# A change to a kernel

A Trainium2 kernel in raw Bass. Each change is traced through the code before it is run; then its result is given, and at the end why.

## The inputs

From the reference program:

~~~python
kernel_name = 'mk_dlrm_tower_d1_rec_r8_039e06'
~~~

The reference program's inputs, by name, type and shape:

~~~text
dense_ctx: float32 [512, 16]
ids: int32 [512, 32]
tbl_0: float32 [125000, 64]
tbl_1: float32 [1000, 64]
tbl_2: float32 [1250, 64]
tbl_3: float32 [125000, 64]
tbl_4: float32 [12500, 64]
tbl_5: float32 [1000, 64]
tbl_6: float32 [1000, 64]
tbl_7: float32 [1250, 64]
tbl_8: float32 [12500, 64]
tbl_9: float32 [1250, 64]
tbl_10: float32 [1250, 64]
tbl_11: float32 [125000, 64]
tbl_12: float32 [1250, 64]
tbl_13: float32 [1250, 64]
tbl_14: float32 [1000, 64]
tbl_15: float32 [1250, 64]
tbl_16: float32 [12500, 64]
tbl_17: float32 [1000, 64]
tbl_18: float32 [1000, 64]
tbl_19: float32 [1250, 64]
tbl_20: float32 [1000, 64]
tbl_21: float32 [12500, 64]
tbl_22: float32 [1250, 64]
tbl_23: float32 [12500, 64]
tbl_24: float32 [12500, 64]
tbl_25: float32 [1250, 64]
tbl_26: float32 [1250, 64]
tbl_27: float32 [1000, 64]
tbl_28: float32 [12500, 64]
tbl_29: float32 [1250, 64]
tbl_30: float32 [1250, 64]
tbl_31: float32 [1000, 64]
W_top1: float32 [272, 512]
b_top1: float32 [512]
W_top2: float32 [512, 256]
b_top2: float32 [256]
W_top3: float32 [256, 1]
L0_rec_W0: float32 [128, 1024]
L0_rec_b0: float32 [128]
L0_rec_W1: float32 [128, 4096]
L0_rec_b1: float32 [128]
~~~

## The kernel

This version passes the check below.

~~~python
from contextlib import ExitStack
import numpy as np
import concourse.bass as bass
from concourse import mybir
B, F, DE, H = 512, 32, 64, 128
P = 128
NC = B // P
HF = F // 2
NS = HF // 2
NX = HF * HF
NBK = 2 * NS
BW = HF + 4
NP = NBK * BW
NQ = 4
CW = NP // NQ
TB = HF + 1
NT = NBK // NQ * TB
NN = NT + 1
BP = P // 2
KB = 4
NK = BP // KB
NJ = NK // 2
KP = 2 * KB
XW = HF + NS
PPS = 2
F1, F2 = 512, 256
DC = 16
NG = 8
NDT = (NN + 3) // 4
NE = 9
VORDER = [*[("near", m) for m in range(HF)], *[("cross", m) for m in range(HF, F)],
          *[("near", m) for m in range(HF, F)], *[("cross", m) for m in range(HF)]]
XPAIR = {0: 0, 2: 1, 4: 2, 6: 3}
TURN = ((8, 4), (20, 5), (23, 6), (26, 7))
def coefficient_groups(j):
    return range(NE + 2 * j, min(NE + 2 * j + 2, NDT))
def bank_uses():
    uses = [("x", 0, g) for g in range(NG - 1)] + [("d", 0, n) for n in range(NE)] + [("x", 0, NG - 1)]
    for c in range(NC):
        for j in range(NJ):
            if c == 0:
                uses += [("d", 0, n) for n in coefficient_groups(j)]
            else:
                uses += [(layer, c - 1, 0) for layer, at in (("h1", 1), ("h2", 4), ("y", 7)) if at == j]
            if c < NC - 1 and j in XPAIR:
                uses.append(("x", c + 1, XPAIR[j]))
        if c < NC - 1:
            uses += [("x", c + 1, g) for _, g in TURN]
    return uses
def build(nc, ids, tables, near_a, near_b, cross_a, cross_b, w1t, w0z, b0, b1, ctxt, wt1, bt1, wt2, bt2, wt3, out):
    f32, i32 = mybir.dt.float32, mybir.dt.int32
    ALU, ACT = mybir.AluOpType, mybir.ActivationFunctionType
    with ExitStack() as ctx:
        def sb(name, shape, dt=f32):
            return ctx.enter_context(nc.sbuf_tensor(name, shape, dt))
        def sem(name):
            return ctx.enter_context(nc.semaphore(name))
        xt_n, u_n = BP * 2 * XW, CW * P
        U_AT = 2 * xt_n
        D_AT = U_AT + u_n
        MAIN_N = U_AT + 2 * u_n
        main = sb("main", [P, MAIN_N])
        XT = main[:, 0:U_AT].rearrange("p (c b m) -> p c b m", c=2, m=2 * XW)
        U = main[:, U_AT:MAIN_N].rearrange("p (c n h b) -> p c n h b", c=2, h=2, b=BP)
        W1T = main[:, U_AT:U_AT + F * H].rearrange("p (m o) -> p m o", m=F)
        near_at = U_AT + F * H
        NEAR, NEAR_B = [main[:, near_at + i * NQ * NN:near_at + (i + 1) * NQ * NN].rearrange("p (q n) -> p q n", q=NQ)
                        for i in range(2)]
        cross_at = near_at + 2 * NQ * NN
        CROSS, CROSS_B = [main[:, cross_at + i * NX:cross_at + (i + 1) * NX] for i in range(2)]
        assert cross_at + 2 * NX <= D_AT and NN <= CW
        D = main[:, D_AT:D_AT + NN * P].rearrange("p (n q m) -> p n q m", q=NQ, m=F)
        coef = sb("coef", [P, NN * H])
        DT = coef[:, :].rearrange("p (n o) -> p n o", o=H)
        FX = coef[:, 0:F * NX].rearrange("p (m n) -> p m n", m=F)
        def in_main(at, dims):
            return bass.AP(main[:, 0:1].tensor, at, [[MAIN_N, P]] + dims)
        def in_fx(at, dims):
            return bass.AP(coef[:, 0:1].tensor, at, [[NN * H, P]] + dims)
        PP = sb("PP", [P, PPS, KP, NP])
        W0Z = sb("W0Z", [P, 8, H])
        ZT = sb("ZT", [P, 2, P])
        XG = sb("XG", [P, F + 1, DE])
        WT1, WT1C, WT2 = sb("WT1", [P, 2, F1]), sb("WT1C", [DC, F1]), sb("WT2", [P, 4, F2])
        H1, H2, Y = sb("H1", [P, 4, P]), sb("H2", [P, 2, P]), sb("Y", [1, B])
        CTX = sb("CTX", [DC, B])
        ident = sb("ident", [P, P])
        idx = sb("idx", [P, NC, F], i32)
        b0s, b1s = sb("b0s", [P, 1]), sb("b1s", [P, 1])
        b64 = sb("b64", [P, 2])
        bt1s, bt2s, wt3s = sb("bt1s", [P, 4]), sb("bt2s", [P, 2]), sb("wt3s", [P, 2])
        psum = ctx.enter_context(nc.psum_tensor("psum", [P, 8, 512], f32))
        bank = [psum[:, i, :] for i in range(8)]
        ids_in, cross_in, near_in, small_in = sem("ids_in"), sem("cross_in"), sem("near_in"), sem("small_in")
        w1_in = [sem(f"w1_in{i}") for i in range(4)]
        w0z_in, mlp_in = sem("w0z_in"), sem("mlp_in")
        id_zero, id_done = sem("id_zero"), sem("id_done")
        gathered = [sem(f"gathered{i}") for i in range(NQ)]
        zeroed = sem("zeroed")
        cross_sum, near_sum, b_sum = sem("cross_sum"), sem("near_sum"), sem("b_sum")
        v_mm, v_ev = sem("v_mm"), sem("v_ev")
        moved = sem("moved")
        dt_mm = sem("dt_mm")
        pair_act, pair_dve = sem("pair_act"), sem("pair_dve")
        x_mm = sem("x_mm")
        xt_full, wrapped = sem("xt_full"), sem("wrapped")
        pp_ready, e_ready = sem("pp_ready"), sem("e_ready")
        t_mm, u_ev = sem("t_mm"), sem("u_ev")
        z_mm, z_ev = sem("z_mm"), sem("z_ev")
        h1_mm, h1_ev, h2_mm, h2_ev = sem("h1_mm"), sem("h1_ev"), sem("h2_mm"), sem("h2_ev")
        y_mm, y_ev, out_done = sem("y_mm"), sem("y_ev"), sem("out_done")
        pair_uses = bank_uses()
        pair_bank, pair_out, counts = {}, {}, {pair_act: 0, pair_dve: 0}
        for i, use in enumerate(pair_uses):
            by = pair_dve if use[0] == "d" and use[2] % 2 and use[2] < NE else pair_act
            counts[by] += 1
            pair_bank[use] = 4 + i % 2
            pair_out[use] = by, counts[by]
        pair_before = dict(zip(pair_uses[2:], pair_uses))
        def coefficient_slot(n):
            return coef[:, 4 * n * H:min(4 * n + 4, NN) * H]
        block = ctx.enter_context(nc.Block())
        @block.sync
        def _(sp):
            sp.dma_start(idx[:, :, :], ids).then_inc(ids_in, 16)
            for i in range(4):
                sp.dma_start(W1T[:, 8 * i:8 * i + 8, :], w1t[:, 8 * i:8 * i + 8, :]).then_inc(w1_in[i], 16)
                if i == 1:
                    sp.dma_start(CROSS, cross_a).then_inc(cross_in, 16)
                    sp.dma_start(CROSS_B, cross_b).then_inc(cross_in, 16)
            sp.dma_start(W0Z[:, :, :], w0z).then_inc(w0z_in, 16)
            sp.dma_start(WT1[:, :, :], wt1[0:2 * P, :].rearrange("(k p) n -> p k n", p=P)).then_inc(mlp_in, 16)
            sp.dma_start(WT1C[:, :], wt1[2 * P:, :]).then_inc(mlp_in, 16)
            sp.dma_start(WT2[:, :, :], wt2.rearrange("(k p) n -> p k n", p=P)).then_inc(mlp_in, 16)
            sp.wait_ge(y_ev, 1)
            sp.dma_start(out.rearrange("b o -> o b"), Y[:, :]).then_inc(out_done, 16)
            sp.wait_ge(out_done, 16)
        @block.gpsimd
        def _(pool):
            pool.memset(ident[:, :], 0.0).then_inc(id_zero, 1)
            pool.wait_ge(id_zero, 1)
            pool.affine_select(out=ident[:, :], in_=ident[:, :], compare_op=ALU.not_equal, fill=1.0, base=0,
                               pattern=[[-1, P]], channel_multiplier=1).then_inc(id_done, 1)
            pool.wait_ge(ids_in, 16)
            for c in range(NC):
                if c:
                    pool.wait_ge(wrapped, c)
                for f in range(F):
                    if c and f % 8 == 0:
                        pool.wait_ge(gathered[f // 8], 128 * c)
                    if c and f % 4 == 0:
                        pool.wait_ge(x_mm, NG * (c - 1) + f // 4 + 1)
                    pool.indirect_dma_start(
                        out=XG[:, f, :], out_offset=None, in_=tables[f],
                        in_offset=bass.IndirectOffsetOnAxis(ap=idx[:, c, f:f + 1], axis=0),
                    ).then_inc(gathered[f // 8], 16)
        @block.vector
        def _(dve):
            v = nc.vector
            ends = PP[:, :, :, :].rearrange("p s b (n w) -> p (s b) n w", w=BW)
            v.memset(ends[:, :, 0:1, BW - 1], 1.0).then_inc(zeroed, 1)
            v.memset(ends[:, :, 1:NBK, BW - 1], 0.0).then_inc(zeroed, 1)
            v.memset(NEAR[:, 1:NQ, NT:NN], 0.0).then_inc(zeroed, 1)
            dve.wait_ge(near_in, 48)
            for q, n in ((0, HF), (1, 0)):
                v.tensor_tensor(NEAR[:, q::2, n:NT], NEAR[:, q::2, n:NT], NEAR_B[:, q::2, n:NT], ALU.add).then_inc(near_sum, 1)
            dve.wait_ge(cross_in, 32)
            v.tensor_tensor(CROSS, CROSS, CROSS_B, ALU.add).then_inc(cross_sum, 1)
            dve.wait_ge(small_in, 96)
            v.tensor_scalar_mul(b64[:, 0:1], b0s[:, :], float(DE)).then_inc(b_sum, 1)
            v.tensor_scalar_mul(b64[:, 1:2], b1s[:, :], float(DE)).then_inc(b_sum, 1)
            def move(half, second):
                m0, base = (0, HF * NX) if half else (HF, 0)
                turn = 1 if half else -1
                for s in range(1 if second else 0, NS + 1):
                    if s == NS:
                        parts = (0, 4), (4, NS)
                    else:
                        cut = HF - s if half else s
                        parts = (0, cut), (cut, HF)
                    for j0, j1 in parts:
                        if j1 == j0:
                            continue
                        if s == NS:
                            q, n, step = 2 * half + j0 // 4, HF, TB
                        else:
                            q, n, step = 2 * half + s // 4, s % 4 * TB + j0, 1
                        d = in_main(D_AT + n * P + q * F + m0, [[step * P, j1 - j0], [1, HF]])
                        other = (j0 + turn * s) % HF
                        off = base + (other * NX + j0 * HF if second else j0 * NX + other * HF)
                        last = v.tensor_tensor(d, d, in_fx(off, [[NX + HF, j1 - j0], [1, HF]]), ALU.add)
                        if (s, j1) == (NS, NS):
                            last.then_inc(moved, 1)
                        yield
            def moves(half):
                yield from move(half, False)
                dve.wait_ge(moved, 3 - 2 * half)
                yield from move(half, True)
            def wrap_field(c):
                dve.wait_ge(gathered[0], 128 * (c + 1))
                v.tensor_copy(XG[:, F, :], XG[:, 0, :]).then_inc(wrapped, 1)
            def coefficients_out(n):
                if pair_out["d", 0, n][0] is pair_dve:
                    dve.wait_ge(dt_mm, n + 1)
                    slot = coefficient_slot(n)
                    v.tensor_copy(slot, bank[pair_bank["d", 0, n]][:, 0:slot.shape[1]]).then_inc(pair_dve, 1)
            dve.wait_ge(v_ev, F)
            for _ in moves(1):
                pass
            wrap_field(0)
            dve.wait_ge(v_ev, 2 * F)
            for _ in moves(0):
                pass
            for n in range(NE):
                coefficients_out(n)
            def repeat(c):
                dve.wait_ge(*pair_out["x", c, NG - 1])
                at = (c % 2) * xt_n
                v.tensor_copy(in_main(at, [[2 * XW, BP], [NS + F, 2], [1, NS]]),
                              in_main(at + HF, [[2 * XW, BP], [NS, 2], [1, NS]])).then_inc(xt_full, 1)
                dve.wait_ge(xt_full, c + 1)
            def products(c, j):
                n = NJ * c + j
                if n >= PPS:
                    dve.wait_ge(t_mm, 2 * (n - PPS + 1))
                pp = PP[:, n % PPS].rearrange("p b (s w) -> p b s w", w=BW)
                x0 = (c % 2) * xt_n + KP * j * 2 * XW + NS
                for g in range(2):
                    at = x0 + g * HF
                    v.tensor_tensor(pp[:, :, g * NS:(g + 1) * NS, 0:HF],
                                    in_main(at, [[2 * XW, KP], [0, NS], [1, HF]]),
                                    in_main(at, [[2 * XW, KP], [2 * g - 1, NS], [1, HF]]), ALU.mult)
                x = XT[:, c % 2, KP * j:KP * j + KP, NS:NS + F].rearrange("p b (g m) -> p b g m", g=2)
                v.tensor_tensor(pp[:, :, :, HF].rearrange("p b (g m) -> p b g m", g=2),
                                x[:, :, :, 0:NS], x[:, :, :, NS:HF], ALU.mult).then_inc(pp_ready, 1)
            for c in range(NC):
                repeat(c)
                for j in range(NJ):
                    products(c, j)
                    if j == NJ - 3 and c < NC - 1:
                        wrap_field(c + 1)
            for k in (1, 3):
                dve.wait_ge(h1_mm, 4 * (NC - 1) + k + 1)
                v.tensor_scalar(H1[:, k, :], bank[k][:, 0:P], bt1s[:, k:k + 1], 0.0, ALU.add, ALU.max).then_inc(h1_ev, 1)
            dve.wait_ge(h2_mm, 2 * NC)
            v.tensor_scalar(H2[:, 1, :], bank[5][:, 0:P], bt2s[:, 1:2], 0.0, ALU.add, ALU.max).then_inc(h2_ev, 1)
        @block.scalar
        def _(act):
            a = nc.scalar
            def copy(dst, src):
                return a.activation(dst, src, ACT.Copy)
            for dst, src in ((NEAR[:, :, 0:NT], near_a), (NEAR_B[:, :, 0:NT], near_b), (NEAR[:, 0, NT:NN], b0)):
                act.dma_start(dst, src).then_inc(near_in, 16)
            for dst, src in ((b0s[:, :], b0), (b1s[:, :], b1), (bt1s[:, :], bt1), (bt2s[:, :], bt2),
                             (wt3s[:, :], wt3), (CTX[:, :], ctxt)):
                act.dma_start(dst, src).then_inc(small_in, 16)
            for n, (what, m) in enumerate(VORDER):
                act.wait_ge(v_mm, n + 1)
                src = bank[n % 4]
                if what == "near":
                    copy(D[:, :, :, m].rearrange("p n q -> p q n"),
                         src[:, 0:NQ * NN].rearrange("p (q n) -> p q n", q=NQ)).then_inc(v_ev, 1)
                elif m < HF:
                    copy(FX[:, m, :], src[:, 0:NX]).then_inc(v_ev, 1)
                else:
                    copy(FX[:, m, :].rearrange("p (j a) -> p a j", a=HF),
                         src[:, 0:NX].rearrange("p (a j) -> p a j", a=HF)).then_inc(v_ev, 1)
            def dt_out(n):
                if pair_out["d", 0, n][0] is pair_act:
                    act.wait_ge(dt_mm, n + 1)
                    slot = coefficient_slot(n)
                    copy(slot, bank[pair_bank["d", 0, n]][:, 0:slot.shape[1]]).then_inc(pair_act, 1)
            def x_out(c, g):
                act.wait_ge(x_mm, NG * c + g + 1)
                src = bank[pair_bank["x", c, g]].rearrange("p (m b) -> p b m", m=4)
                xt = XT[:, c % 2]
                at = NS + 4 * g
                copy(xt[0:64, :, at:at + 4], src[0:64, 0:BP, :])
                n = 4 if g < NG - 1 else 3
                last = copy(xt[64:128, :, at + 1:at + 1 + n], src[64:128, BP:P, 0:n])
                if n == 3:
                    last = copy(xt[64:128, :, NS:NS + 1], src[64:128, BP:P, 3:4])
                last.then_inc(pair_act, 1)
            def e_columns(n):
                c, j = divmod(n, NJ)
                act.wait_ge(*pair_out["x", c, NG - 1])
                if n >= PPS:
                    act.wait_ge(t_mm, 2 * (n - PPS + 1))
                copy(PP[:, n % PPS].rearrange("p b (s w) -> p b s w", w=BW)[:, :, :, HF + 1:HF + 3],
                     XT[:, c % 2, KP * j:KP * j + KP, NS:NS + F].rearrange("p b (s w) -> p b s w", w=2)).then_inc(e_ready, 1)
            for g in range(NG - 1):
                x_out(0, g)
            for n in range(NE):
                dt_out(n)
            x_out(0, NG - 1)
            e_columns(0)
            e_columns(1)
            act.wait_ge(b_sum, 2)
            def moments_out(c, k):
                n = NK * c + k
                act.wait_ge(t_mm, n + 1)
                if c == 1 and k == 0:
                    act.wait_ge(dt_mm, NDT)
                if c >= 2 and k == 0:
                    act.wait_ge(z_mm, c - 1)
                copy(U[:, c % 2, :, :, KB * k:KB * k + KB].rearrange("p n h i -> p h n i"),
                     psum[:, 2 * (n % 2):2 * (n % 2) + 2, 0:KB * CW].rearrange("p h (i n) -> p h n i", i=KB)).then_inc(u_ev, 1)
            def z_out(c):
                act.wait_ge(z_mm, c + 1)
                a.activation(ZT[:, 1, :], bank[6][:, 0:P], ACT.Identity, bias=b64[:, 1:2]).then_inc(z_ev, 1)
                a.activation(ZT[:, 0, :], bank[7][:, 0:P], ACT.Identity, bias=b64[:, 0:1]).then_inc(z_ev, 1)
            def layer_out(c, j):
                if j == 1:
                    act.wait_ge(h1_mm, 4 * (c + 1))
                    for k in range(4):
                        last = a.activation(H1[:, k, :], bank[pair_bank["h1", c, 0]][:, k * P:k * P + P], ACT.Relu,
                                            bias=bt1s[:, k:k + 1])
                elif j == 4:
                    act.wait_ge(h2_mm, 2 * (c + 1))
                    for n in range(2):
                        last = a.activation(H2[:, n, :], bank[pair_bank["h2", c, 0]][:, n * P:n * P + P], ACT.Relu,
                                            bias=bt2s[:, n:n + 1])
                elif j == 7:
                    act.wait_ge(y_mm, c + 1)
                    last = copy(Y[:, P * c:P * c + P], bank[pair_bank["y", c, 0]][0:1, 0:P])
                else:
                    return
                last.then_inc(pair_act, 1)
            for c in range(NC):
                for j in range(NJ):
                    moments_out(c, 2 * j)
                    moments_out(c, 2 * j + 1)
                    if j < NJ - 2:
                        e_columns(NJ * c + j + 2)
                    if c == 0:
                        for n in coefficient_groups(j):
                            dt_out(n)
                    else:
                        layer_out(c - 1, j)
                    if c < NC - 1 and j in XPAIR:
                        x_out(c + 1, XPAIR[j])
                if c < NC - 1:
                    for _, g in TURN:
                        x_out(c + 1, g)
                    e_columns(NJ * (c + 1))
                    e_columns(NJ * (c + 1) + 1)
                z_out(c)
            for k in (0, 2):
                act.wait_ge(h1_mm, 4 * (NC - 1) + k + 1)
                a.activation(H1[:, k, :], bank[k][:, 0:P], ACT.Relu, bias=bt1s[:, k:k + 1]).then_inc(h1_ev, 1)
            act.wait_ge(h2_mm, 2 * (NC - 1) + 1)
            a.activation(H2[:, 0, :], bank[4][:, 0:P], ACT.Relu, bias=bt2s[:, 0:1]).then_inc(h2_ev, 1)
            act.wait_ge(y_mm, NC)
            copy(Y[:, B - P:B], bank[6][0:1, 0:P]).then_inc(y_ev, 1)
        @block.tensor
        def _(pe):
            mm, transpose = nc.tensor.matmul, nc.tensor.transpose
            for n, (what, m) in enumerate(VORDER):
                if n == 0:
                    pe.wait_ge(near_sum, 2)
                    pe.wait_ge(zeroed, 3)
                if n == HF:
                    pe.wait_ge(cross_sum, 1)
                if n < F and m % 8 == 0:
                    pe.wait_ge(w1_in[m // 8], 16)
                if n >= 4:
                    pe.wait_ge(v_ev, n - 3)
                pairs = CROSS if what == "cross" else NEAR.rearrange("p q n -> p (q n)")
                mm(bank[n % 4][:, 0:pairs.shape[1]], W1T[:, m, :], pairs, start=True, stop=True).then_inc(v_mm, 1)
            def coefficients(n):
                pe.wait_ge(*pair_out[pair_before["d", 0, n]])
                if n == 0:
                    pe.wait_ge(moved, 4)
                to = bank[pair_bank["d", 0, n]]
                for i in range(min(4, NN - 4 * n)):
                    last = transpose(to[:, i * P:(i + 1) * P], D[:, 4 * n + i].rearrange("p q m -> p (q m)"), ident[:, :])
                last.then_inc(dt_mm, 1)
            def x_group(c, g):
                if g == 0:
                    pe.wait_ge(gathered[0], 128 * (c + 1))
                if g % 2 and g < 7:
                    pe.wait_ge(gathered[g // 2 + 1], 128 * (c + 1))
                if g == 7:
                    pe.wait_ge(wrapped, c + 1)
                if (use := ("x", c, g)) in pair_before:
                    pe.wait_ge(*pair_out[pair_before[use]])
                for i in range(4):
                    last = transpose(bank[pair_bank[use]][:, i * P:(i + 1) * P],
                                     XG[:, 4 * g + i:4 * g + i + 2, :].rearrange("p f d -> p (f d)"), ident[:, :])
                last.then_inc(x_mm, 1)
            pe.wait_ge(id_done, 1)
            for g in range(NG - 1):
                x_group(0, g)
            for n in range(NE):
                coefficients(n)
            x_group(0, NG - 1)
            def moments(c, k):
                n = NK * c + k
                if k % 2 == 0:
                    pe.wait_ge(pp_ready, n // 2 + 1)
                    pe.wait_ge(e_ready, n // 2 + 1)
                if n == 0:
                    pe.wait_ge(v_ev, 2 * F)
                if n >= 2:
                    pe.wait_ge(u_ev, n - 1)
                for i in range(KB):
                    for q in range(NQ):
                        for h in range(2):
                            lo = BP * h
                            last = mm(bank[2 * (n % 2) + h][F * q:F * q + F, i * CW:i * CW + CW],
                                      XT[lo:lo + BP, c % 2, KB * k + i, NS:NS + F],
                                      PP[lo:lo + BP, n // 2 % PPS, k % 2 * KB + i, q * CW:q * CW + CW], start=True, stop=True)
                last.then_inc(t_mm, 1)
            def contract(c):
                if c:
                    pe.wait_ge(z_ev, 2 * c)
                z1, z0 = bank[6][:, 0:P], bank[7][:, 0:P]
                pe.wait_ge(u_ev, NK * (c + 1))
                if c == 0:
                    pe.wait_ge(w0z_in, 16)
                for n in range(8):
                    mm(z0, W0Z[:, n, :], U[:, c % 2, n // 2 * BW + TB + n % 2].rearrange("p h b -> p (h b)"),
                       start=n == 0, stop=n == 7)
                    yield
                for n in range(NN):
                    if c == 0 and n % 4 == 0:
                        pe.wait_ge(*pair_out["d", 0, n // 4])
                    at = n // TB * BW + n % TB if n < NT else BW - 1
                    last = mm(z1, DT[:, n, :], U[:, c % 2, at].rearrange("p h b -> p (h b)"), start=n == 0, stop=n == NN - 1)
                    if n == NN - 1:
                        last.then_inc(z_mm, 1)
                    yield
            def layer_1(c, k, to):
                if k == 0:
                    pe.wait_ge(z_ev, 2 * (c + 1))
                    if c == 0:
                        pe.wait_ge(mlp_in, 48)
                cols = slice(k * P, (k + 1) * P)
                mm(to, WT1[:, 0, cols], ZT[:, 0, :], start=True, stop=False)
                mm(to, WT1[:, 1, cols], ZT[:, 1, :], start=False, stop=False)
                mm(to, WT1C[:, cols], CTX[:, P * c:P * c + P], start=False, stop=True).then_inc(h1_mm, 1)
            def layer_2(n, to):
                for k in range(4):
                    last = mm(to, WT2[:, k, n * P:(n + 1) * P], H1[:, k, :], start=k == 0, stop=k == 3)
                last.then_inc(h2_mm, 1)
            def layer_3(to):
                for k in range(2):
                    last = mm(to, wt3s[:, k:k + 1], H2[:, k, :], start=k == 0, stop=k == 1)
                last.then_inc(y_mm, 1)
            def layers(c, j):
                if j in (1, 2):
                    if j == 1:
                        pe.wait_ge(*pair_out[pair_before["h1", c, 0]])
                    for k in (2 * j - 2, 2 * j - 1):
                        layer_1(c, k, bank[pair_bank["h1", c, 0]][:, k * P:k * P + P])
                elif j == 4:
                    pe.wait_ge(*pair_out[pair_before["h2", c, 0]])
                    pe.wait_ge(*pair_out["h1", c, 0])
                    for n in range(2):
                        layer_2(n, bank[pair_bank["h2", c, 0]][:, n * P:n * P + P])
                elif j == 7:
                    pe.wait_ge(*pair_out[pair_before["y", c, 0]])
                    pe.wait_ge(*pair_out["h2", c, 0])
                    layer_3(bank[pair_bank["y", c, 0]][0:1, 0:P])
            for c in range(NC):
                for j in range(NJ):
                    moments(c, 2 * j)
                    moments(c, 2 * j + 1)
                    if c == 0:
                        for n in coefficient_groups(j):
                            coefficients(n)
                    else:
                        layers(c - 1, j)
                    if c < NC - 1 and j in XPAIR:
                        x_group(c + 1, XPAIR[j])
                tiles = contract(c)
                if c < NC - 1:
                    for count, g in TURN:
                        for _ in range(count):
                            next(tiles, None)
                        x_group(c + 1, g)
                for _ in tiles:
                    pass
            for k in range(4):
                layer_1(NC - 1, k, bank[k][:, 0:P])
            pe.wait_ge(h1_ev, 4)
            for n in range(2):
                layer_2(n, bank[4 + n][:, 0:P])
            pe.wait_ge(h2_ev, 2)
            layer_3(bank[6][0:1, 0:P])
def kernel(**inputs):
    import concourse.bacc as bacc
    from concourse.bass_utils import run_bass_kernel_spmd
    a = {n: np.asarray(x) for n, x in inputs.items()}
    w0 = a["L0_rec_W0"].reshape(H, F, F)
    i, j = [], []
    for q in range(NQ):
        g = q // 2
        for block in range(4):
            s = 4 * (q % 2) + block
            for n, shift in [(n, s) for n in range(HF)] + [(s, NS)]:
                i.append(HF * g + n)
                j.append(HF * g + (n + (shift if g else -shift)) % HF)
    arrays = {
        "ids": a["ids"].reshape(NC, P, F).transpose(1, 0, 2),
        **{f"tbl_{f}": a[f"tbl_{f}"] for f in range(F)},
        "near_a": w0[:, i, j].reshape(H, NQ, NT), "near_b": w0[:, j, i].reshape(H, NQ, NT),
        "cross_a": w0[:, :HF, HF:].reshape(H, NX), "cross_b": w0[:, HF:, :HF].transpose(0, 2, 1).reshape(H, NX),
        "w1t": a["L0_rec_W1"].reshape(H, F, H).transpose(2, 1, 0),
        "w0z": w0.reshape(H, F, 4, 8).transpose(2, 1, 3, 0).reshape(P, 8, H),
        "b0": a["L0_rec_b0"].reshape(H, 1), "b1": a["L0_rec_b1"].reshape(H, 1),
        "ctxt": a["dense_ctx"].T, "wt1": a["W_top1"], "bt1": a["b_top1"].reshape(4, P).T,
        "wt2": a["W_top2"], "bt2": a["b_top2"].reshape(2, P).T, "wt3": a["W_top3"].reshape(2, P).T,
    }
    arrays = {n: np.ascontiguousarray(x) for n, x in arrays.items()}
    nc = bacc.Bacc("TRN2", target_bir_lowering=False, num_devices=1)
    d = {n: nc.dram_tensor(f"in_{n}", x.shape, mybir.dt.from_np(x.dtype), kind="ExternalInput").ap()
         for n, x in arrays.items()}
    out = nc.dram_tensor("out", (B, 1), mybir.dt.float32, kind="ExternalOutput").ap()
    build(nc, d["ids"], [d[f"tbl_{f}"] for f in range(F)], d["near_a"], d["near_b"], d["cross_a"], d["cross_b"],
          d["w1t"], d["w0z"], d["b0"], d["b1"], d["ctxt"], d["wt1"], d["bt1"], d["wt2"], d["bt2"], d["wt3"], out)
    r = run_bass_kernel_spmd(nc, [{f"in_{n}": x for n, x in arrays.items()}], core_ids=[0])
    return r.results[0]["out"]
~~~

## The check

Each version is built for the chip and then run in the instruction-level simulator with its race detector on. The run must end, and the outputs must be finite and agree with the reference within bounds. A version can fail by a data race, a semaphore race, a deadlock, NaN or inf, wrong values, a read of memory that it has not written, or a refusal by the build. The simulator fills memory that was never written with NaN and refuses most reads of bytes that still belong to an earlier tile.

## Change 1, to the kernel above

~~~diff
--- before.py
+++ after.py
@@ -148,8 +148,10 @@
                 for f in range(F):
                     if c and f % 8 == 0:
                         pool.wait_ge(gathered[f // 8], 128 * c)
+                    if c == 0 and f % 4 == 0 and f >= 12:
+                        pool.wait_ge(v_mm, 2 * (f - 8))
                     if c and f % 4 == 0:
-                        pool.wait_ge(x_mm, NG * (c - 1) + f // 4 + 1)
+                        pool.wait_ge(x_mm, NG * c + f // 4 - 1)
                     pool.indirect_dma_start(
                         out=XG[:, f, :], out_offset=None, in_=tables[f],
                         in_offset=bass.IndirectOffsetOnAxis(ap=idx[:, c, f:f + 1], axis=0),
~~~

### Trace

1. The diff, in order.
   - First addition: the pool queue, for `c == 0` and f = 12, 16, 20, 24, 28, waits on `v_mm` for `2 * (f - 8)`.
   - Second line: for `c >= 1` and each f that is a multiple of 4, the threshold on `x_mm` goes from `NG * (c - 1) + f // 4 + 1` to `NG * c + f // 4 - 1`.
   - Semaphores touched: `v_mm`, `x_mm`. The buffer guarded is `XG`. No operand, shape or bank changes.

2. First addition: thresholds are 8, 16, 24, 32, 40. `v_mm` is raised by one in `mm(bank[n % 4]..., start=True, stop=True).then_inc(v_mm, 1)`, 64 times over `VORDER` (32 near and 32 cross). Could PE need a gather to reach 40? That loop waits on `near_sum`, `zeroed`, `cross_sum`, `w1_in` and `v_ev`. `near_sum` and `cross_sum` come from DVE after `near_in` and `cross_in`; `v_ev` comes from ACT copies that wait on `v_mm`.

3. DVE inside this stretch waits for `v_ev` F, then `moves(1)`, then `wrap_field(0)`, which waits for `gathered[0]` at 128. Fields 0 to 7 carry no new wait, so that is met. ACT's `v_ev` loop does not wait for DVE's moves. All 40 increments therefore arrive without any gather, and the new waits end. Only PE raises `v_mm`, in order, and it is never cleared, so a second waiter makes no ambiguity.

4. Second line, numbers for c = 1 (NG = 8): f = 0 gives 7, f = 4 gives 8, f = 8 gives 9, f = 12 gives 10, f = 16 gives 11, f = 20 gives 12, f = 24 gives 13, f = 28 gives 14. Formerly these were 1 through 8. Every threshold rose by 6, so no overwrite of `XG` can come earlier than before. The write-after-read hazard on `XG` is not opened; the question is instead whether each count can be reached.

5. Who raises `x_mm`: `last.then_inc(x_mm, 1)` in `x_group`, one per group. Chunk 0 issues g = 0..6 and then 7, reaching 8. Chunk 1 issues through `XPAIR = {0: 0, 2: 1, 4: 2, 6: 3}` at j = 0, 2, 4, 6 of chunk 0's loop, then `TURN` g = 4 to 7. So 9 means group (1, 0) is done, and 10 means (1, 1) is done.

6. Pool at c = 1, f = 0: `wrapped` at 1, `gathered[0]` at 128, and `x_mm` at 7 are all met by chunk 0. f = 4 needs 8, met once `x_group(0, NG - 1)` has run. That completes fields 0 to 7, so `gathered[0]` reaches 256. The PE wait for (1, 0) is `gathered[0]` at 128 * 2 = 256; it is met, its bank wait is ACT work on earlier uses, and `x_mm` becomes 9.

7. f = 8: `gathered[1]` at 128 is met, `x_mm` at 9 is met. Fields 8 to 11 are issued; `gathered[1]` climbs to 128 + 4 * 16 = 192. f = 12: the pool waits for `x_mm` at 10, that is, for (1, 1).

8. Can (1, 1) run? For g = 1 the line is `if g % 2 and g < 7: pe.wait_ge(gathered[g // 2 + 1], 128 * (c + 1))`, so `gathered[1]` at 256. `then_inc(gathered[f // 8], 16)` assigns fields 8 to 15 to it, and 256 needs all eight of chunk 1. Fields 12 to 15 sit behind the pool's wait at f = 12, so the count stays at 192.

9. Could another increment release either side? `gathered[1]` is raised only by these gathers; `x_mm` only by PE transposes, and PE is blocked in `x_group(1, 1)` at j = 2 of chunk 0. The pool queue is in order, so fields 12 to 15 cannot be issued past the wait. The two waits form a cycle.

10. The other engines: DVE stops later, in `products` on `t_mm`, since PE issues no further `moments`. ACT stops on `t_mm` likewise. `sp` waits for `y_ev`, which never comes. Later cycles (f = 20 needs 12, against group (1, 3), which waits for `gathered[2]` at 256) are of the same kind but are never reached.

11. Weighing: the new `v_mm` waits are satisfiable, no hazard is loosened, and nothing is changed that the build would refuse. The raised `x_mm` threshold at c = 1, f = 12 waits for a transpose group that itself waits for fields 12 to 15. This does not depend on timing. The forecast is a hang during chunk 0's moment loop.

Verdict before the run: it deadlocks (chance of passing: 2 in 100).

### Result

The version deadlocked.

~~~text
DeadlockException: Deadlock detected!
simulate(): machine quiescent with 20 timeline(s) still parked — deadlock:
  core 0 I-1751: parked on SemWait { wait: SyncWait { sync_type: semaphore, id: 113, ant_name: Some("gathered1"), wait_mode: sem_ge_imm, wait_value: Some(256), wait_reg: None }, receive_overhead_ns: 12 }
  core 0 I-219: parked on SemWait { wait: SyncWait { sync_type: semaphore, id: 126, ant_name: Some("x_mm"), wait_mode: sem_ge_imm, wait_value: Some(10), wait_reg: None }, receive_overhead_ns: 8 }
  core 0 I-617: parked on SemWait { wait: SyncWait { sync_type: semaphore, id: 131, ant_name: Some("t_mm"), wait_mode: sem_ge_imm, wait_value: Some(8), wait_reg: None }, receive_overhead_ns: 7 }
  core 0 I-64: parked on SemWait { wait: SyncWait { sync_type: semaphore, id: 140, ant_name: Some("y_ev"), wait_mode: sem_ge_imm, wait_value: Some(1), wait_reg: None }, receive_overhead_ns: 0 }
[cut]
~~~

## Trying a fix

Steps 7 to 9 found this: `gathered1` at 256 is PE in `x_group(1, 1)`, `x_mm` at 10 is the pool threshold at f = 12, and `t_mm` at 8 is DVE. Both halves of each eight-field unit need one reachable threshold; f = 20 and 28 need it too.

~~~diff
--- before.py
+++ after.py
@@ -152,5 +152,5 @@
                         pool.wait_ge(v_mm, 2 * (f - 8))
                     if c and f % 4 == 0:
-                        pool.wait_ge(x_mm, NG * c + f // 4 - 1)
+                        pool.wait_ge(x_mm, NG * c + f // 8 * 2 - 1)
                     pool.indirect_dma_start(
                         out=XG[:, f, :], out_offset=None, in_=tables[f],
~~~

For c = 1 the thresholds become 7, 9, 11, 13, two blocks each. Groups (1, 1), (1, 3) and (1, 5) await the units gathered behind 9, 11 and 13, and those counts need only the groups up to (1, 0), (1, 2) and (1, 4). Every threshold stays above the original, so no overwrite of `XG` comes early. The main risk is a hidden cycle through `wrapped`; that wait needs only `gathered[0]`, behind 7, so it looks small. Chance of passing: 95 in 100.

The patched version passed the check.

The run confirms that the raised waits end without a race in the simulator; no chip ran it. The patch cures the cycle. It gives up one count at f = 4, 12, 20 and 28 of each later chunk; at f = 4 the old 8 was reachable. The forecast's "that wait needs only `gathered[0]`" is false: `wrap_field(1)` also stands behind `products(0, 5)`, which waits for `t_mm` at 8.

## Why change 1 failed

The deciding rule, from the code: a gather may not wait for a count of transpose groups when one of the groups counted needs that gather's own batch of eight fields or a later one. Before the change the highest threshold of chunk c was `NG * c`, at f = 28, which counts only groups of earlier chunks, so no gather waited for a group of its own chunk. The cycle is in the program's own waits, so a chip would hang too (not run).

The trace in hindsight. The forecast was right, with the right cause: steps 7 to 9 decided it.

Step 10 is false in "ACT stops on `t_mm` likewise". PE has finished moments through k = 5, so `t_mm` is 6; `moments_out(0, 5)` needs 6 and `e_columns(4)` needs 6, both met. ACT then parks in `x_out(1, 1)`, whose wait is `x_mm` at 8 + 1 + 1 = 10. DVE does stop on `t_mm`: `products(0, 5)` needs 8, the value printed for I-617.

The result settles that the new `v_mm` waits in steps 2 and 3 end, since the run got past them; the patched version keeps them.

To carry over. When a gather's throttle threshold is raised on a consumer's count, compute which consumer group it names and check that neither this group nor one before it waits, directly or through another engine, for a gather still queued behind the throttle, whether of the same batch or a later one.
